# Pacing of the row gathers on the Pool queue in the edge-sum stage (`Sums.gather`)

A Trainium2 kernel in raw Bass, reviewed for correctness before it was run.

## The reference

~~~python
import numpy as np
import jax
import jax.numpy as jnp
def _softmax(x, axis=-1):
    return jax.nn.softmax(x, axis=axis)
def _gelu(x):
    return jax.nn.gelu(x, approximate=True)
def _silu(x):
    return jax.nn.silu(x)
def _sigmoid(x):
    return jax.nn.sigmoid(x)
def _layernorm(x, axis=-1, eps=1e-05):
    m = jnp.mean(x, axis=axis, keepdims=True)
    v = jnp.var(x, axis=axis, keepdims=True)
    return (x - m) / jnp.sqrt(v + eps)
def _scatter_add(tgt, idx, src, axis=0):
    return tgt.at[idx].add(src)
def _segment_sum(src, seg, n):
    return jax.ops.segment_sum(src, seg, n)
kernel_name = 'mk_gnn_ffn_d2_gnn_r16_f87fe8'
def setup_inputs(seed: int=0):
    np.random.seed(seed)
    _w = jnp.asarray
    def _rec_inputs():
        import jax
        import jax.numpy as jnp
        _gk = jax.random.key(seed)
        x = -0.0003713 + 1 * jax.random.normal(jax.random.fold_in(_gk, 1), (3125, 256), jnp.float32)
        src = jax.random.randint(jax.random.fold_in(_gk, 2), (50000,), 0, 3125, jnp.int32)
        dst = jnp.minimum((3125 * jax.random.uniform(jax.random.fold_in(_gk, 3), (50000,)) ** 2.0).astype(jnp.int32), 49999)
        _o = jnp.argsort(dst, stable=True)
        src = src[_o]
        dst = dst[_o]
        edge_attr_64 = -5.3897e-05 + 0.999841 * jax.random.normal(jax.random.fold_in(_gk, 12), (50000, 64), jnp.float32)
        return (x, src, dst, edge_attr_64)
    x, src, dst, edge_attr_64 = _rec_inputs()
    def _L0_gnn_setup():
        import jax, jax.numpy as jnp
        import numpy as np
        N_NODES = 3125
        N_EDGES = 25000
        D_NODE = 256
        D_EDGE = 64
        LN_EPS = 1e-06
        def _layer_norm(x, scale, bias):
            mu = jnp.mean(x, axis=-1, keepdims=True)
            var = jnp.mean(jnp.square(x - mu), axis=-1, keepdims=True)
            return (x - mu) * jax.lax.rsqrt(var + LN_EPS) * scale + bias
        def _glorot(key, shape):
            fan_in, fan_out = shape
            std = jnp.sqrt(2.0 / (fan_in + fan_out))
            return std * jax.random.normal(key, shape, dtype=jnp.float32)
        def _relu_mlp_skip(x, Ws, bs):
            n = len(Ws)
            for i, (W, b) in enumerate(zip(Ws, bs)):
                y = x @ W + b
                if i < n - 1:
                    y = jax.nn.relu(y)
                x = x + y if y.shape[-1] == x.shape[-1] else y
            return x
        key = jax.random.key(seed)
        ks = jax.random.split(key, 10)
        inp = {'nodes': jax.random.normal(ks[0], (N_NODES, D_NODE), dtype=jnp.float32), 'edges': jax.random.normal(ks[1], (N_EDGES, D_EDGE), dtype=jnp.float32), 'senders': jax.random.randint(ks[2], (N_EDGES,), 0, N_NODES, dtype=jnp.int32), 'receivers': jax.random.randint(ks[3], (N_EDGES,), 0, N_NODES, dtype=jnp.int32), 'W_message': _glorot(ks[4], (D_NODE + D_EDGE, D_NODE)), 'mlp_W0': _glorot(ks[5], (D_NODE, D_NODE)), 'mlp_b0': jnp.zeros((D_NODE,), jnp.float32), 'mlp_W1': _glorot(ks[6], (D_NODE, D_NODE)), 'mlp_b1': jnp.zeros((D_NODE,), jnp.float32), 'mlp_W2': _glorot(ks[7], (D_NODE, D_NODE)), 'mlp_b2': jnp.zeros((D_NODE,), jnp.float32), 'ln_aggr_scale': jnp.ones((D_NODE,), jnp.float32), 'ln_aggr_bias': jnp.zeros((D_NODE,), jnp.float32), 'ln_out_scale': jnp.ones((D_NODE,), jnp.float32), 'ln_out_bias': jnp.zeros((D_NODE,), jnp.float32)}
        return inp
    _L0_gnn_all = _L0_gnn_setup()
    _L0_gnn_in = {k: v for k, v in _L0_gnn_all.items() if k in ('W_message', 'mlp_W0', 'mlp_b0', 'mlp_W1', 'mlp_b1', 'mlp_W2', 'mlp_b2', 'ln_aggr_scale', 'ln_aggr_bias', 'ln_out_scale', 'ln_out_bias')}
    del _L0_gnn_all
    def _L0_ffn_setup():
        import jax, jax.numpy as jnp
        import numpy as np
        B, S, H, F, E, K = (8, 256, 256, 512, 16, 2)
        EPS = 1e-05
        key = jax.random.key(seed)
        ks = jax.random.split(key, 9)
        sc = 0.02
        return {'x': jax.random.normal(ks[0], (B, S, H), dtype=jnp.float32), 'gate_w': jax.random.normal(ks[1], (H, E), dtype=jnp.float32) * sc, 'gate_b': jnp.zeros((E,), dtype=jnp.float32), 'w1': jax.random.normal(ks[2], (E, H, F), dtype=jnp.float32) * sc, 'b1': jnp.zeros((E, F), dtype=jnp.float32), 'w2': jax.random.normal(ks[3], (E, F, H), dtype=jnp.float32) * sc, 'b2': jnp.zeros((E, H), dtype=jnp.float32), 'gamma': jnp.ones((H,), dtype=jnp.float32), 'beta': jnp.zeros((H,), dtype=jnp.float32)}
    _L0_ffn_all = _L0_ffn_setup()
    _L0_ffn_in = {k: v for k, v in _L0_ffn_all.items() if k in ('gate_w', 'gate_b', 'w1', 'b1', 'w2', 'b2', 'gamma', 'beta')}
    del _L0_ffn_all
    def _L1_gnn_setup():
        import jax, jax.numpy as jnp
        import numpy as np
        N = 6250
        E = 100000
        IN_FEATS = 256
        OUT_FEATS = 256
        MAXK = 32
        def _maxk(x, k):
            _, idx = jax.lax.top_k(x, k)
            rows = jnp.arange(x.shape[0])[:, None]
            mask = jnp.zeros_like(x).at[rows, idx].set(1.0)
            return x * mask
        key = jax.random.key(seed)
        k1, k2, k3, k4, k5 = jax.random.split(key, 5)
        feat = jax.random.normal(k1, (N, IN_FEATS), dtype=jnp.float32)
        W_self = jax.random.normal(k2, (IN_FEATS, OUT_FEATS), dtype=jnp.float32) * (1.0 / np.sqrt(IN_FEATS))
        W_neigh = jax.random.normal(k3, (IN_FEATS, OUT_FEATS), dtype=jnp.float32) * (1.0 / np.sqrt(IN_FEATS))
        src = jax.random.randint(k4, (E,), 0, N, dtype=jnp.int64)
        dst = jax.random.randint(k5, (E,), 0, N, dtype=jnp.int64)
        return {'feat': feat, 'W_self': W_self, 'W_neigh': W_neigh, 'src': src, 'dst': dst}
    _L1_gnn_all = _L1_gnn_setup()
    _L1_gnn_in = {k: v for k, v in _L1_gnn_all.items() if k in ('W_self', 'W_neigh')}
    del _L1_gnn_all
    def _L1_ffn_setup():
        import jax, jax.numpy as jnp
        import numpy as np
        NUM_EXPERTS = 8
        TOP_K = 2
        B, S, D = (8, 512, 256)
        def _moe(tokens, router_w, w1, b1, w2, b2):
            N = tokens.shape[0]
            E = router_w.shape[0]
            logits = tokens.astype(jnp.float32) @ router_w.astype(jnp.float32).T
            probs = jax.nn.softmax(logits, axis=-1)
            rw, re = jax.lax.top_k(probs, TOP_K)
            if TOP_K > 1:
                rw = rw / jnp.maximum(rw.sum(-1, keepdims=True), 1e-12)
            rw = rw.astype(tokens.dtype)
            combine = jnp.zeros((N, E), tokens.dtype).at[jnp.arange(N)[:, None], re].set(rw)
            out = tokens
            for e in range(E):
                h = jax.nn.gelu(tokens @ w1[e] + b1[e], approximate=False)
                y = h @ w2[e] + b2[e]
                out = out + combine[:, e:e + 1] * y
            return out
        key = jax.random.key(seed)
        ks = jax.random.split(key, 4)
        scale = 1.0 / np.sqrt(D).astype(np.float32)
        return {'input_embeddings': jax.random.normal(ks[0], (B, S, D), jnp.float32), 'router_w': jax.random.normal(ks[1], (NUM_EXPERTS, D), jnp.float32) * scale, 'w1': jax.random.normal(ks[2], (NUM_EXPERTS, D, D), jnp.float32) * scale, 'b1': jnp.zeros((NUM_EXPERTS, D), jnp.float32), 'w2': jax.random.normal(ks[3], (NUM_EXPERTS, D, D), jnp.float32) * scale, 'b2': jnp.zeros((NUM_EXPERTS, D), jnp.float32)}
    _L1_ffn_all = _L1_ffn_setup()
    _L1_ffn_in = {k: v for k, v in _L1_ffn_all.items() if k in ('router_w', 'w1', 'b1', 'w2', 'b2')}
    del _L1_ffn_all
    return {'x': x, 'src': src, 'dst': dst, 'edge_attr_64': edge_attr_64, 'L0_gnn_W_message': _L0_gnn_in['W_message'], 'L0_gnn_mlp_W0': _L0_gnn_in['mlp_W0'], 'L0_gnn_mlp_b0': _L0_gnn_in['mlp_b0'], 'L0_gnn_mlp_W1': _L0_gnn_in['mlp_W1'], 'L0_gnn_mlp_b1': _L0_gnn_in['mlp_b1'], 'L0_gnn_mlp_W2': _L0_gnn_in['mlp_W2'], 'L0_gnn_mlp_b2': _L0_gnn_in['mlp_b2'], 'L0_gnn_ln_aggr_scale': _L0_gnn_in['ln_aggr_scale'], 'L0_gnn_ln_aggr_bias': _L0_gnn_in['ln_aggr_bias'], 'L0_gnn_ln_out_scale': _L0_gnn_in['ln_out_scale'], 'L0_gnn_ln_out_bias': _L0_gnn_in['ln_out_bias'], 'L0_ffn_gate_w': _L0_ffn_in['gate_w'], 'L0_ffn_gate_b': _L0_ffn_in['gate_b'], 'L0_ffn_w1': _L0_ffn_in['w1'], 'L0_ffn_b1': _L0_ffn_in['b1'], 'L0_ffn_w2': _L0_ffn_in['w2'], 'L0_ffn_b2': _L0_ffn_in['b2'], 'L0_ffn_gamma': _L0_ffn_in['gamma'], 'L0_ffn_beta': _L0_ffn_in['beta'], 'L1_gnn_W_self': _L1_gnn_in['W_self'], 'L1_gnn_W_neigh': _L1_gnn_in['W_neigh'], 'L1_ffn_router_w': _L1_ffn_in['router_w'], 'L1_ffn_w1': _L1_ffn_in['w1'], 'L1_ffn_b1': _L1_ffn_in['b1'], 'L1_ffn_w2': _L1_ffn_in['w2'], 'L1_ffn_b2': _L1_ffn_in['b2']}
def reference(x, src, dst, edge_attr_64, L0_gnn_W_message, L0_gnn_mlp_W0, L0_gnn_mlp_b0, L0_gnn_mlp_W1, L0_gnn_mlp_b1, L0_gnn_mlp_W2, L0_gnn_mlp_b2, L0_gnn_ln_aggr_scale, L0_gnn_ln_aggr_bias, L0_gnn_ln_out_scale, L0_gnn_ln_out_bias, L0_ffn_gate_w, L0_ffn_gate_b, L0_ffn_w1, L0_ffn_b1, L0_ffn_w2, L0_ffn_b2, L0_ffn_gamma, L0_ffn_beta, L1_gnn_W_self, L1_gnn_W_neigh, L1_ffn_router_w, L1_ffn_w1, L1_ffn_b1, L1_ffn_w2, L1_ffn_b2):
    import jax
    import jax.numpy as jnp
    def _L0_gnn_ref(nodes, edges, senders, receivers, W_message, mlp_W0, mlp_b0, mlp_W1, mlp_b1, mlp_W2, mlp_b2, ln_aggr_scale, ln_aggr_bias, ln_out_scale, ln_out_bias):
        import jax, jax.numpy as jnp
        import numpy as np
        N_NODES = 3125
        N_EDGES = 25000
        D_NODE = 256
        D_EDGE = 64
        LN_EPS = 1e-06
        def _layer_norm(x, scale, bias):
            mu = jnp.mean(x, axis=-1, keepdims=True)
            var = jnp.mean(jnp.square(x - mu), axis=-1, keepdims=True)
            return (x - mu) * jax.lax.rsqrt(var + LN_EPS) * scale + bias
        def _glorot(key, shape):
            fan_in, fan_out = shape
            std = jnp.sqrt(2.0 / (fan_in + fan_out))
            return std * jax.random.normal(key, shape, dtype=jnp.float32)
        def _relu_mlp_skip(x, Ws, bs):
            n = len(Ws)
            for i, (W, b) in enumerate(zip(Ws, bs)):
                y = x @ W + b
                if i < n - 1:
                    y = jax.nn.relu(y)
                x = x + y if y.shape[-1] == x.shape[-1] else y
            return x
        total_nodes = nodes.shape[0]
        sender_features = nodes[senders]
        msg_in = jnp.concatenate([sender_features, edges], axis=-1)
        messages = msg_in @ W_message
        agg = jax.ops.segment_sum(messages, receivers, num_segments=total_nodes)
        h = _layer_norm(jax.nn.relu(agg) + nodes, ln_aggr_scale, ln_aggr_bias)
        nodes_out = _relu_mlp_skip(h, [mlp_W0, mlp_W1, mlp_W2], [mlp_b0, mlp_b1, mlp_b2])
        nodes_new = _layer_norm(nodes + nodes_out, ln_out_scale, ln_out_bias)
        return nodes_new
    def _L0_ffn_ref(x, gate_w, gate_b, w1, b1, w2, b2, gamma, beta):
        import jax, jax.numpy as jnp
        import numpy as np
        B, S, H, F, E, K = (8, 256, 256, 512, 16, 2)
        EPS = 1e-05
        gate_logits = x @ gate_w + gate_b
        topk_vals, topk_idx = jax.lax.top_k(gate_logits, K)
        topk_w = jax.nn.softmax(topk_vals, axis=-1)
        h = jax.nn.relu(jnp.einsum('bsh,ehf->bsef', x, w1) + b1)
        expert_out = jnp.einsum('bsef,efh->bseh', h, w2) + b2
        sel = jnp.take_along_axis(expert_out, topk_idx[:, :, :, None], axis=2)
        moe = jnp.sum(topk_w[..., None] * sel, axis=2)
        y = x + moe
        mu = jnp.mean(y, axis=-1, keepdims=True)
        var = jnp.var(y, axis=-1, keepdims=True)
        return (y - mu) / jnp.sqrt(var + EPS) * gamma + beta
    def _L1_gnn_ref(feat, W_self, W_neigh, src, dst):
        import jax, jax.numpy as jnp
        import numpy as np
        N = 6250
        E = 100000
        IN_FEATS = 256
        OUT_FEATS = 256
        MAXK = 32
        def _maxk(x, k):
            _, idx = jax.lax.top_k(x, k)
            rows = jnp.arange(x.shape[0])[:, None]
            mask = jnp.zeros_like(x).at[rows, idx].set(1.0)
            return x * mask
        n = feat.shape[0]
        h_self = feat @ W_self
        h_neigh = feat @ W_neigh
        h_sparse = _maxk(h_neigh, MAXK)
        msg = h_sparse[src]
        summed = jax.ops.segment_sum(msg, dst, num_segments=n)
        deg = jax.ops.segment_sum(jnp.ones((src.shape[0],), dtype=feat.dtype), dst, num_segments=n)
        neigh = summed / jnp.maximum(deg, 1.0)[:, None]
        return h_self + neigh
    def _L1_ffn_ref(input_embeddings, router_w, w1, b1, w2, b2):
        import jax, jax.numpy as jnp
        import numpy as np
        NUM_EXPERTS = 8
        TOP_K = 2
        B, S, D = (8, 512, 256)
        def _moe(tokens, router_w, w1, b1, w2, b2):
            N = tokens.shape[0]
            E = router_w.shape[0]
            logits = tokens.astype(jnp.float32) @ router_w.astype(jnp.float32).T
            probs = jax.nn.softmax(logits, axis=-1)
            rw, re = jax.lax.top_k(probs, TOP_K)
            if TOP_K > 1:
                rw = rw / jnp.maximum(rw.sum(-1, keepdims=True), 1e-12)
            rw = rw.astype(tokens.dtype)
            combine = jnp.zeros((N, E), tokens.dtype).at[jnp.arange(N)[:, None], re].set(rw)
            out = tokens
            for e in range(E):
                h = jax.nn.gelu(tokens @ w1[e] + b1[e], approximate=False)
                y = h @ w2[e] + b2[e]
                out = out + combine[:, e:e + 1] * y
            return out
        b, s, d = input_embeddings.shape
        tokens = input_embeddings.reshape(b * s, d)
        return _moe(tokens, router_w, w1, b1, w2, b2).reshape(b, s, d)
    x = x + _L0_gnn_ref(_layernorm(x, axis=-1), edge_attr_64, src, dst, L0_gnn_W_message, L0_gnn_mlp_W0, L0_gnn_mlp_b0, L0_gnn_mlp_W1, L0_gnn_mlp_b1, L0_gnn_mlp_W2, L0_gnn_mlp_b2, L0_gnn_ln_aggr_scale, L0_gnn_ln_aggr_bias, L0_gnn_ln_out_scale, L0_gnn_ln_out_bias)
    x = x + _L0_ffn_ref(_layernorm(x, axis=-1)[None], L0_ffn_gate_w, L0_ffn_gate_b, L0_ffn_w1, L0_ffn_b1, L0_ffn_w2, L0_ffn_b2, L0_ffn_gamma, L0_ffn_beta)[0]
    x = x + _L1_gnn_ref(_layernorm(x, axis=-1), L1_gnn_W_self, L1_gnn_W_neigh, src, dst)
    x = x + _L1_ffn_ref(_layernorm(x, axis=-1)[None], L1_ffn_router_w, L1_ffn_w1, L1_ffn_b1, L1_ffn_w2, L1_ffn_b2)[0]
    return x
_drawn_inputs = setup_inputs
def setup_inputs(seed=0):
    import zlib
    import numpy as np
    out = dict(_drawn_inputs(seed))
    spreads = {'L0_gnn_mlp_b0': (0.0, 0.1),
     'L0_gnn_mlp_b1': (0.0, 0.275),
     'L0_gnn_mlp_b2': (0.0, 0.295),
     'L0_gnn_ln_aggr_scale': (1.0, 0.2),
     'L0_gnn_ln_aggr_bias': (0.0, 0.1),
     'L0_gnn_ln_out_scale': (1.0, 0.2),
     'L0_gnn_ln_out_bias': (0.0, 0.1),
     'L0_ffn_gate_b': (0.0, 0.1),
     'L0_ffn_b1': (0.0, 0.632),
     'L0_ffn_b2': (0.0, 0.1),
     'L0_ffn_gamma': (1.0, 0.2),
     'L0_ffn_beta': (0.0, 0.1),
     'L1_ffn_b1': (0.0, 0.6),
     'L1_ffn_b2': (0.0, 0.426)}
    factors = {}
    for name, (base, spread) in spreads.items():
        noise = np.random.default_rng([zlib.crc32(name.encode()), seed]).standard_normal(out[name].shape)
        drawn = base * np.exp(spread * noise) if base else spread * noise
        out[name] = jnp.asarray(drawn.astype(out[name].dtype))
    for name, factor in factors.items():
        out[name] = (out[name] * factor).astype(out[name].dtype)
    return out
~~~

## The kernel before

This version passed the check below.

Parts that the change does not touch are left out, as marked.

~~~python
from contextlib import ExitStack
from itertools import groupby
import numpy as np
import concourse.bass as bass
from concourse import mybir
P = 128
F32 = mybir.dt.float32
I32 = mybir.dt.int32
U32 = mybir.dt.uint32
ALU = mybir.AluOpType
ACT = mybir.ActivationFunctionType
AX_X = mybir.AxisListType.X
ds = bass.ds
TU = 5
GC = 4
GU = 2
GR = 8
HR = 4
ER = 4
BU = 4
FAR = 1.0e6
def build(nc, a, out):
    N, D = a["x"].shape
    E_N, DE = a["edge_attr_64"].shape
    T = -(-N // P)
    NPAD = T * P
    LAST = N - (T - 1) * P
    IT = T // TU
    assert IT * TU == T and D == 256
    GE = GC * P
    NG = -(-E_N // GE)
    GI = NG // GU
    assert GI * GU == NG and NG <= P
    E_LAST = E_N - (NG - 1) * GE
    P_LAST = E_LAST // GC
    assert P_LAST * GC == E_LAST
    WIN = NPAD + P
    K2 = D // P
    LAGS = 5
    AHEAD = 2
    EARLY = T - 2
    SUM_STEPS = AHEAD + EARLY - 1 + LAGS
    groups_by = [0] + [round(NG * (u + 1) / SUM_STEPS) for u in range(SUM_STEPS)]
    assert IT > 2 and SUM_STEPS > EARLY + AHEAD
    def groups_of(u):
        return range(groups_by[u], groups_by[u + 1]) if u < SUM_STEPS else range(0)
    def step_of(n):
        return n + AHEAD if n < EARLY else SUM_STEPS + n - EARLY
    def groups_before(u):
        return groups_by[min(u, SUM_STEPS)]
    def base_limit(g):
        done = [T - 1 - n for n in range(T) if groups_before(step_of(n)) <= NG - 1 - g]
        return (min(done) - 1) * P if done else NPAD
    E0, _, F0 = a["L0_ffn_w1"].shape
    E1, _, F1 = a["L1_ffn_w1"].shape
    def n_blocks(experts):
        most = 2 * N // P + experts
        return -(-most // BU) * BU
    NB0, NB1 = n_blocks(E0), n_blocks(E1)
    XS_ROWS = max(NB0, NB1) * P
    n_dram = nc.dram_tensor("n_rows", [NPAD, D], F32, kind="Internal").ap()
    token_dram = nc.dram_tensor("token_rows", [NPAD, D], F32, kind="Internal").ap()
    hs_dram = nc.dram_tensor("sparse_rows", [NPAD, D], F32, kind="Internal").ap()
    ys_dram = nc.dram_tensor("expert_out", [XS_ROWS, D], F32, kind="Internal").ap()
    with ExitStack() as ctx:
        def sb(name, shape, dt=F32, c=ctx):
            return c.enter_context(nc.sbuf_tensor(name, shape, dt))
        def pb(name, shape, c=ctx):
            return c.enter_context(nc.psum_tensor(name, shape, F32))
        step_sems = []
        def sem(name):
            step_sems.append(nc.alloc_semaphore(name=name))
            return step_sems[-1]
        def held_sem(name):
            return ctx.enter_context(nc.semaphore(name))
        def end_step():
            nc.clear_and_free_semaphores(step_sems)
            step_sems.clear()
            nc.all_engine_barrier()
        carried = {e: held_sem(e + "_carried") for e in ("dve", "pool", "pe")}
        def hold(eng, name, semaphore, value):
            eng.wait_ge(semaphore, value)
            eng.sem_inc(carried[name], 1)
        X = sb("X", [P, T, D])
        NR = sb("NR", [P, T, D])
        sumT = sb("sumT", [P, 3, WIN])
        ident = sb("ident", [P, P])
        ones = sb("ones", [P, P])
        before = sb("before", [P, P])
        iota_w = sb("iota_w", [P, P])
        win_off = sb("win_off", [P, T])
        row_far = sb("row_far", [P, T])
        src_tab = sb("src_tab", [P, NG, GC], I32)
        rel_tab = sb("rel_tab", [P, NG + 1, GC])
        base_row = sb("base_row", [1, NG], I32)
        iterations_left = sb("iterations_left", [1, IT], I32)
        wide_flag = sb("wide_flag", [1, 1], I32)
        mixed_flag = sb("mixed_flag", [1, 1], I32)
        order_flag = sb("order_flag", [1, 1], I32)
        deg_inv = sb("deg_inv", [P, T])
        row_1 = sb("row_1", [P, T])
        logit0 = sb("logit0", [P, T, E0])
        logit1 = sb("logit1", [P, T, E1])
        token = sb("token", [P, max(NB0, NB1)], I32)
        eps5 = sb("eps5", [P, 1])
        eps6 = sb("eps6", [P, 1])
        top_w = sb("top_w", [P, T, 2])
        slot = sb("slot", [P, T, 2], I32)
        block_expert = sb("block_expert", [1, max(NB0, NB1)], I32)
        w_nodes = sb("w_nodes", [P, K2, D])
        w_edges = sb("w_edges", [DE + 1, D + 1])
        w_mlp = sb("w_mlp", [P, 3, K2, D])
        b_mlp = sb("b_mlp", [P, 3, K2])
        ln_rows = sb("ln_rows", [P, 4, D])
        gate_w0 = sb("gate_w0", [P, K2, E0])
        gate_b0 = sb("gate_b0", [P, E0])
        gate_w1 = sb("gate_w1", [P, K2, E1])
        router_rows = sb("router_rows", [E1, D])
        w_dense = sb("w_dense", [P, K2, 2 * D])
        FJ0, FJ1 = F0 // P, F1 // P
        b1_cols0 = sb("b1_cols0", [P, E0 * FJ0])
        b1_cols1 = sb("b1_cols1", [P, E1 * FJ1])
        aggr_cols = sb("aggr_cols", [P, 2, K2])
        s_w = held_sem("weights_loaded")
        N_LOADS = 13
        LN_NAMES = ["L0_gnn_ln_out_scale", "L0_gnn_ln_out_bias",
                    "L0_ffn_gamma", "L0_ffn_beta"]
        OUT_S, OUT_B, FFN_S, FFN_B = (ln_rows[:, k, :] for k in range(4))
        with ExitStack() as c1:
            srci = sb("srci", [NG, GE], I32, c1)
            dsti = sb("dsti", [NG, GE], I32, c1)
            srcf = sb("srcf", [NG, GE], F32, c1)
            dstf = sb("dstf", [NG, GE], F32, c1)
            dlow = sb("dlow", [NG, GE], F32, c1)
            ends = sb("ends", [NG, 2], F32, c1)
            endr = sb("endr", [1, 2, NG], F32, c1)
            rowid = sb("rowid", [P, T], I32, c1)
            iota_i = sb("iota_i", [P, P], I32, c1)
            offi = sb("offi", [P, T], I32, c1)
            limit = sb("limit", [1, NG], F32, c1)
            late = sb("late", [1, NG], F32, c1)
            st = sb("st", [P, T, 6], F32, c1)
            mv = sb("mv", [P, T, 2], F32, c1)
            rs = sb("rs", [P, T], F32, c1)
            mrs = sb("mrs", [P, T], F32, c1)
            b1r0 = sb("b1r0", [E0 * FJ0, P], F32, c1)
            b1r1 = sb("b1r1", [E1 * FJ1, P], F32, c1)
            bmr = sb("bmr", [5 * K2, P], F32, c1)
            ps_w = pb("ps_w", [P, 512], c1)
            ps_t = pb("ps_t", [P, GC, P], c1)
            ps_u = pb("ps_u", [P, GC, P], c1)
            ps_e = pb("ps_e", [P, 512], c1)
            ps_b = pb("ps_b", [P, 512], c1)
            x_in = [sem(f"x_loaded{p}") for p in range(IT)]
            s_edges, s_n = sem("edges_loaded"), sem("norm_stored")
            s_st, s_jo, s_nm = sem("stats_taken"), sem("stats_joined"), sem("normalized")
            s_pad, s_cst, s_pc = sem("pads_set"), sem("consts_set"), sem("pool_chain")
            s_tr, s_end, s_rowp, s_row, s_bb, s_dv = (sem("edges_transposed"), sem("ends_found"),
                                                           sem("ends_transposed"), sem("base_row_ready"), sem("base_broadcast"), sem("dve_chain"))
            s_wt, s_fl = sem("weights_turned"), sem("flags")
            s_sq, s_rs = sem("deviation"), sem("deviation_inverse")
            s_mr, s_na, s_rows = sem("scaled_mean"), sem("normalized_by_act"), sem("rows_to_turn_loaded")
            ON_DVE, N_ROWS = 2, 8
            G_MAIN, X_MAIN = (NG - 1) // 16 * 16, LAST // 16 * 16
            assert 0 < G_MAIN < NG - 1 and 0 < X_MAIN < LAST
            block = c1.enter_context(nc.Block())
            @block.sync
# ... lines 168 to 326 left out
                nc.vector.tensor_tensor(late[:], endr[0:1, 0, :], limit[:], ALU.subtract).then_inc(s_fl, 1)
                dve.wait_ge(s_fl, 1)
                nc.vector.tensor_reduce(endr[0:1, 1, 2:3], late[:], AX_X, ALU.max).then_inc(s_fl, 1)
                dve.wait_ge(s_fl, 2)
                nc.vector.tensor_scalar(endr[0:1, 1, 2:3], endr[0:1, 1, 2:3], 0.0, endr[0:1, 1, 1:2], ALU.is_gt, ALU.max).then_inc(s_fl, 1)
                dve.wait_ge(s_fl, 3)
                nc.vector.tensor_copy(mixed_flag[:], endr[0:1, 1, 2:3])
                nc.vector.tensor_scalar(order_flag[:], endr[0:1, 1, 2:3], 0.5, None, ALU.is_lt)
                dve.wait_ge(s_bb, 1)
                nc.vector.tensor_copy(rel_tab[:, 0:NG, :].rearrange("p g c -> p c g"), ps_u[:, :, 0:NG]).then_inc(s_dv, 1)
                dve.wait_ge(s_dv, 7)
                nc.vector.tensor_tensor(rel_tab[:, 0:NG, :], rel_tab[:, 0:NG, :],
                                        ps_b[:, 0:NG].unsqueeze(2).to_broadcast([P, NG, GC]), ALU.subtract).then_inc(s_dv, 1)
                dve.wait_ge(s_wt, 1)
                at = 0
                for to in (b1_cols0[:], b1_cols1[:], b_mlp[:].rearrange("p l k -> p (l k)"), aggr_cols[:].rearrange("p l k -> p (l k)"), gate_w1[:, 0, :], gate_w1[:, 1, :]):
                    n = to.shape[1]
                    nc.vector.tensor_copy(to, ps_w[:, at:at + n])
                    at += n
        def when(eng, flag):
            return eng.If(eng.value_load(flag[0:1, 0:1], min_val=0, max_val=1) > 0)
        def tile_of(t3, t):
            return t3[:, ds(t, 1), :].rearrange("p a d -> p (a d)")
        def rows_of(dram, t):
            return dram[ds(t * P, P), :]
        def turn2(ps_cols, rows, ready):
            for k in range(K2):
                last = nc.tensor.transpose(ps_cols[:, k * P:(k + 1) * P], rows[:, k * P:(k + 1) * P], ident[:])
            last.then_inc(ready, 1)
        def tile_steps(eng, step, most, peeled=1):
            def turn(i, u):
                def at(lag, with_round=False):
                    t = i * TU + u - lag
                    if isinstance(t, int) and not 0 <= t < T:
                        return None
                    return (t, (u - lag) % TU, i + (u - lag) // TU) if with_round else (t, (u - lag) % TU)
                step(at)
            for i in range(peeled):
                for u in range(TU):
                    turn(i, u)
            with eng.Fori(peeled, IT) as i:
                for u in range(TU):
                    turn(i, u)
            for u in range(most):
                turn(IT, u)
        def tile_steps_back(eng, step, most):
            def turn(i, u, down=None):
                def at(lag, with_round=False):
                    t = turn_of(i, down, u - lag)
                    if isinstance(t.n, int) and not 0 <= t.n < T:
                        return None
                    return (t, (u - lag) % TU, i + (u - lag) // TU) if with_round else (t, (u - lag) % TU)
                step(at)
            for i in range(2):
                for u in range(TU):
                    turn(i, u)
            with eng.Fori(2, IT) as i:
                down = eng.value_load(iterations_left[0:1, ds(i, 1)], min_val=0, max_val=IT - 3)
                for u in range(TU):
                    turn(i, u, down)
            for u in range(most):
                turn(IT, u)
        def wait_tile(eng, semaphore, t, ago=0, per=1):
            n = ((t.n if isinstance(t, Turn) else t) + 1 - ago) * per
            if not (isinstance(n, int) and n <= 0):
                eng.wait_ge(semaphore, n)
        def hold_tile(eng, name, semaphore, t, ago=0, per=1):
            n = ((t.n if isinstance(t, Turn) else t) + 1 - ago) * per
            if not (isinstance(n, int) and n <= 0):
                hold(eng, name, semaphore, n)
        class Stores:
            def __init__(self, tag):
                self.free = [sem(f"{tag}slot_stored{u}") for u in range(TU)]
            def begin(self, sp):
                for u in range(TU):
                    sp.sem_inc(self.free[u], 16)
            def wait_free(self, eng, s, r):
                eng.wait_ge(self.free[s], (r + 1) * 16)
            def hold_free(self, name, eng, s, r):
                hold(eng, name, self.free[s], (r + 1) * 16)
            def store(self, sp, out, rows, s):
                sp.dma_start(out, rows).then_inc(self.free[s], 16)
            def wait_all(self, sp):
                for u in range(TU):
                    sp.wait_ge(self.free[u], (T // TU + 1) * 16)
        class Norm:
            def __init__(self, tag, c, eps):
                self.st, self.mv = sb(tag + "st", [P, TU, 6], F32, c), sb(tag + "mv", [P, TU, 2], F32, c)
                self.rs = sb(tag + "rs", [P, TU], F32, c)
                self.stats, self.joined, self.dev, self.inv = (
                    sem(tag + "stats_taken"), sem(tag + "stats_joined"), sem(tag + "deviation"), sem(tag + "deviation_inverse"))
                self.eps = eps
            def take(self, dve, t, s, rows, written):
                self.take_stats(dve, t, s, rows, written)
                self.join_stats(dve, t, s)
            def take_stats(self, dve, t, s, rows, written):
                hold_tile(dve, "dve", written, t)
                nc.vector.bn_stats(self.st[:, s, :], rows).then_inc(self.stats, 1)
            def join_stats(self, dve, t, s):
                hold_tile(dve, "dve", self.stats, t)
                nc.vector.bn_aggr(self.mv[:, s, :], self.st[:, s, :]).then_inc(self.joined, 1)
            def deviation(self, act, t, s):
                wait_tile(act, self.joined, t)
                nc.scalar.activation(self.rs[:, s:s + 1], self.mv[:, s, 1:2], ACT.Sqrt, bias=self.eps).then_inc(self.dev, 1)
            def invert(self, dve, t, s):
                wait_tile(dve, self.dev, t)
                nc.vector.reciprocal(self.rs[:, s:s + 1], self.rs[:, s:s + 1]).then_inc(self.inv, 1)
                wait_tile(dve, self.inv, t)
            def mean(self, s):
                return self.mv[:, s, 0:1]
            def inverse(self, s):
                return self.rs[:, s:s + 1]
        class Turn:
            def __init__(self, n, node):
                self.n, self.node = n, node
        def node_tile(t):
            return t.node
        def turn_of(i, down, e):
            n = i * TU + e
            return Turn(n, T - 1 - n) if isinstance(n, int) else Turn(n, down * TU + (TU - 1 - e))
        class Sums:
            def __init__(self, tag, c, rows_dram, with_edges):
                self.rows_dram, self.with_edges, self.halves = rows_dram, with_edges, 3 if with_edges else 2
                self.G = sb(tag + "G", [P, GR, GC, D], F32, c)
                self.EA = sb(tag + "EA", [P, ER, GC, P], F32, c) if with_edges else None
                self.OH = sb(tag + "OH", [P, HR, GC, P], F32, c)
                self.ps = [pb(f"{tag}ps_sums{b}", [P, 512], c) for b in range(2)]
                self.gathered = [held_sem(f"{tag}gathered{s}") for s in range(GR)]
                self.edges_in = [sem(f"{tag}edges_in{s}") for s in range(ER)]
                self.hot_ready, self.summed, self.added, self.ones_set = (
                    sem(tag + n) for n in ("hot_ready", "summed", "added", "ones_set"))
            def load_edges(self, sp, o):
                g, s = NG - 1 - o, o % ER
                if o >= ER:
                    sp.wait_ge(self.summed, o + 1 - ER)
                if g == NG - 1:
                    to, rows = self.EA[0:P_LAST, s, :, 0:DE], a["edge_attr_64"][g * GE:E_N, :]
                else:
                    to, rows = self.EA[:, s, :, 0:DE], a["edge_attr_64"][g * GE:(g + 1) * GE, :]
                sp.dma_start(to, rows.rearrange("(p c) f -> p c f", c=GC)).then_inc(self.edges_in[s], 16)
            def gather(self, pool, o):
                g, s = NG - 1 - o, o % GR
                if o >= GR:
                    pool.wait_ge(self.summed, o + 1 - GR)
                for k in range(GC):
                    pool.indirect_dma_start(out=self.G[:, s, k, :], out_offset=None, in_=self.rows_dram,
                                            in_offset=bass.IndirectOffsetOnAxis(ap=src_tab[:, g, k:k + 1], axis=0)
                                            ).then_inc(self.gathered[s], 16)
            def products(self, pe, o):
                r, h, e = o % GR, o % HR, o % ER
                pe.wait_ge(self.hot_ready, o + 1)
                if self.with_edges:
                    pe.wait_ge(self.edges_in[e], (o // ER + 1) * 16)
                pe.wait_ge(self.gathered[r], (o // GR + 1) * 16 * GC)
                if o >= 2:
                    pe.wait_ge(self.added, o - 1)
                for half in range(self.halves):
                    for k in range(GC):
                        rows = self.EA[:, e, k, :] if half == 2 else self.G[:, r, k, half * P:(half + 1) * P]
                        last = nc.tensor.matmul(self.ps[o % 2][:, half * P:(half + 1) * P], rows, self.OH[:, h, k, :],
                                                start=(k == 0), stop=(k == GC - 1))
                last.then_inc(self.summed, 1)
            def hot(self, dve, o):
                if o >= NG:
                    return
                if o >= HR:
                    dve.wait_ge(self.summed, o + 1 - HR)
                nc.vector.tensor_tensor(
                    self.OH[:, o % HR, :, :], iota_w[:].unsqueeze(1).to_broadcast([P, GC, P]),
                    rel_tab[:, NG - 1 - o, :].unsqueeze(2).to_broadcast([P, GC, P]),
                    ALU.is_equal).then_inc(self.hot_ready, 1)
            def add(self, dve, o):
                self.hot(dve, o + 2)
                base = dve.value_load(base_row[0:1, NG - 1 - o:NG - o], min_val=0, max_val=NPAD)
                dve.wait_ge(self.summed, o + 1)
                if o >= 1:
                    dve.wait_ge(self.added, o)
                window = sumT[:, 0:self.halves, ds(base, P)]
                nc.vector.tensor_tensor(window, window, self.ps[o % 2][:, 0:self.halves * P].rearrange("p (h w) -> p h w", h=self.halves),
                                        ALU.add).then_inc(self.added, 1)
        class AnyOrder:
            def __init__(self, tag, c, sums):
                self.sums = sums
                self.idx = sb(tag + "idx", [P, GU, GC], I32, c)
                self.rel_s = sb(tag + "rel_s", [P, GC], F32, c)
                self.wbase = sb(tag + "wbase", [1, 1], I32, c)
                self.gathered = [held_sem(f"{tag}any_gathered{s}") for s in range(GU)]
                self.edges_in = [sem(f"{tag}any_edges_in{s}") for s in range(GU)]
                self.w_gath = held_sem(tag + "wide_gathered")
                (self.idx_ready, self.hot_ready, self.summed, self.added, self.ones_set, self.done) = (
                    sem(tag + "any_" + n) for n in ("idx_ready", "hot_ready", "summed", "added", "ones_set", "done"))
                (self.w_idx, self.w_edge, self.w_hot, self.w_sum, self.w_turn, self.w_rel, self.w_free) = (
                    sem(tag + "wide_" + n) for n in ("idx", "edges", "hot", "summed", "turn", "rel", "free"))
            def in_loops(self, eng, body):
                body(0, True)
                with eng.Fori(1, GI) as i:
                    body(i, False)
            def wide_groups(self, eng, group, window=None, end=None):
                with when(eng, wide_flag):
                    with eng.Fori(0, NG) as g:
                        group(g)
                        if window:
                            with eng.Fori(1, T) as w:
                                window(g, w, g * (T - 1) + w)
                    if end:
                        end()
            def sync(self, sp):
                if not self.sums.with_edges:
                    return
                EA = self.sums.EA
                def edge_rows(g):
                    return a["edge_attr_64"][ds(g * GE, GE), :].rearrange("(p c) f -> p c f", c=GC)
                edge_rows_last = a["edge_attr_64"][(NG - 1) * GE:E_N, :].rearrange("(p c) f -> p c f", c=GC)
                def body(i, first, last=False):
                    for s in range(GU):
                        if not first:
                            sp.wait_ge(self.summed, i * GU + s + 1 - GU)
                        if last and s == GU - 1:
                            sp.dma_start(EA[0:P_LAST, s, :, 0:DE], edge_rows_last).then_inc(self.edges_in[s], 16)
                        else:
                            sp.dma_start(EA[:, s, :, 0:DE], edge_rows(i * GU + s)).then_inc(self.edges_in[s], 16)
                body(0, True)
                with sp.Fori(1, GI - 1) as i:
                    body(i, False)
                body(GI - 1, False, True)
                with when(sp, wide_flag):
                    sp.wait_ge(self.summed, NG)
                    sp.dma_start(EA[:, 0, :, 0:DE], edge_rows(0)).then_inc(self.w_edge, 16)
                    with sp.Fori(1, NG - 1) as g:
                        sp.wait_ge(self.w_sum, g * (T - 1))
                        sp.dma_start(EA[:, 0, :, 0:DE], edge_rows(g)).then_inc(self.w_edge, 16)
                    sp.wait_ge(self.w_sum, (NG - 1) * (T - 1))
                    sp.dma_start(EA[0:P_LAST, 0, :, 0:DE], edge_rows_last).then_inc(self.w_edge, 16)
            def pool(self, pool):
                G, rows_dram, idx = self.sums.G, self.sums.rows_dram, self.idx
                def body(i, first):
                    for s in range(GU):
                        hold(pool, "pool", self.idx_ready, i * GU + s + 1)
                        for k in range(GC):
                            pool.indirect_dma_start(out=G[:, s, k, :], out_offset=None, in_=rows_dram,
                                                    in_offset=bass.IndirectOffsetOnAxis(ap=idx[:, s, k:k + 1], axis=0)
                                                    ).then_inc(self.gathered[s], 16)
                self.in_loops(pool, body)
                def wide(g):
                    hold(pool, "pool", self.w_idx, g + 1)
                    for k in range(GC):
                        pool.indirect_dma_start(out=G[:, 0, k, :], out_offset=None, in_=rows_dram,
                                                in_offset=bass.IndirectOffsetOnAxis(ap=idx[:, 0, k:k + 1], axis=0)
                                                ).then_inc(self.w_gath, 16)
                self.wide_groups(pool, wide)
                pool.sem_inc(carried["pool"], 1)
            def act(self, act):
                idx = self.idx
                def body(i, first):
                    for s in range(GU):
                        if not first:
                            act.wait_ge(self.summed, i * GU + s + 1 - GU)
                        nc.scalar.activation(idx[:, s, :], src_tab[:, ds(i * GU + s, 1), :].rearrange("p a c -> p (a c)"),
                                             ACT.Copy).then_inc(self.idx_ready, 1)
                self.in_loops(act, body)
                def wide(g):
                    act.wait_ge(self.w_free, g + 1)
                    nc.scalar.activation(idx[:, 0, :], src_tab[:, ds(g, 1), :].rearrange("p a c -> p (a c)"),
                                         ACT.Copy).then_inc(self.w_idx, 1)
                self.wide_groups(act, wide)
                act.wait_ge(self.done, 1)
            def products(self, s):
                G, EA, OH = self.sums.G, self.sums.EA, self.sums.OH
                for h in range(self.sums.halves):
                    for k in range(GC):
                        rows = EA[:, s, k, :] if h == 2 else G[:, s, k, h * P:(h + 1) * P]
                        last = nc.tensor.matmul(self.sums.ps[s][:, h * P:(h + 1) * P], rows, OH[:, s, k, :],
                                                start=(k == 0), stop=(k == GC - 1))
                return last
            def pe(self, pe):
                if self.sums.with_edges:
                    pe.wait_ge(self.ones_set, 1)
                def body(i, first):
                    for s in range(GU):
                        pe.wait_ge(self.hot_ready, i * GU + s + 1)
                        if self.sums.with_edges:
                            pe.wait_ge(self.edges_in[s], (i + 1) * 16)
                        pe.wait_ge(self.gathered[s], (i + 1) * 16 * GC)
                        if not first:
                            pe.wait_ge(self.added, i * GU + s + 1 - GU)
                        self.products(s).then_inc(self.summed, 1)
                self.in_loops(pe, body)
                def wide(g):
                    if self.sums.with_edges:
                        pe.wait_ge(self.w_edge, (g + 1) * 16)
                    hold(pe, "pe", self.w_gath, (g + 1) * 16 * GC)
# ... lines 618 to 622 left out
            def dve(self, dve):
# ... lines 624 to 633 left out
                def body(i, first):
                    for s in range(GU):
                        if not (first and s < GU - 1):
                            dve.wait_ge(self.summed, i * GU + s + 2 - GU)
                        hot(i * GU + s + 1, (s + 1) % GU).then_inc(self.hot_ready, 1)
                        base = dve.value_load(base_row[0:1, ds(i * GU + s, 1)], min_val=0, max_val=NPAD)
                        dve.wait_ge(self.summed, i * GU + s + 1)
                        if not (first and s == 0):
                            dve.wait_ge(self.added, i * GU + s)
                        add(base, s).then_inc(self.added, 1)
# ... lines 644 to 668 left out
        def sums_and_nodes(tag, rows_dram, with_edges, Stage, beside=None):
            with ExitStack() as c:
# ... lines 671 to 677 left out
                STEPS = step_of(T - 1) + LAGS + 1
# ... lines 679 to 949 left out
        def route(tag, E, NB, logits, of_probs):
            with ExitStack() as c:
# ... lines 952 to 986 left out
                TE = T * E
# ... lines 988 to 996 left out
                def _(pe):
# ... lines 998 to 1000 left out
                    for i in range(IT):
                        pe.wait_ge(s_named, i + 1)
                        for u in range(TU):
                            for k in range(2):
                                last = nc.tensor.matmul(ps_n[0:NB, 0:P], named[:, i % 2, u, k, :], in_place[:, i % 2, u, k, :],
                                                        start=(i == u == k == 0), stop=(i == IT - 1 and u == TU - 1 and k == 1))
                        last.then_inc(s_mm, 1)
                    pe.wait_ge(s_tok, 1)
# ... lines 1009 to 1107 left out
        def experts(tag, E, F, NB, w1, b1_cols, w2, b2, func, on_chip=None):
            FJ = F // P
            COPY_AHEAD = 2
            with ExitStack() as c:
# ... lines 1112 to 1130 left out
                NI = NB // BU
# ... lines 1132 to 1139 left out
                def _(sp):
# ... lines 1141 to 1147 left out
                    def body(i, first):
                        for s in range(BU):
# ... lines 1150 to 1156 left out
                            sp.dma_start(W2[:, s, :, :], w2[ds(e, 1), :, :].rearrange("a (j p) d -> p (a j) d", p=P)).then_inc(w2_in[s], 16)
                            if first and s == 0:
                                sp.dma_start(b2_rows[:], b2.rearrange("(a e) d -> a e d", a=1).to_broadcast([P, E, D])).then_inc(b2_in, 16)
                            if not first:
# ... lines 1161 to 1179 left out
                def _(pe):
# ... lines 1181 to 1210 left out
                    def body(i, first, last=False):
                        for s in range(BU):
                            b = i * BU + s
                            t = (s + 1) % BU
                            if not (last and s == BU - 1):
                                turn(b + 1, t, (i + 1 + (s == BU - 1)) * 16, not (first and s < 1))
                            first_layer(b, s, (i + 1) * 16, not (first and s < 2))
                            if not (first and s == 0):
                                second_layer(b - 1, (s - 1) % BU, (i + (s > 0)) * 16, not (first and s < 3))
                    if on_chip:
                        on_chip.wait(pe)
# ... lines 1222 to 1228 left out
                def _(act):
# ... lines 1230 to 1247 left out
                    def body(i, first, last=False):
                        for s in range(BU):
                            b = i * BU + s
                            if not (last and s == BU - 1):
                                xT_copy(b + 1, (s + 1) % BU, first and s < BU - 1)
                            if not last:
                                index(b + BU, s, False)
# ... lines 1255 to 1263 left out
                def _(dve):
# ... lines 1265 to 1269 left out
                    def body(i, first, last=False):
                        for s in range(BU):
                            b = i * BU + s
                            if on_chip and not (last and s + COPY_AHEAD >= BU):
                                copy_first(b + COPY_AHEAD, (s + COPY_AHEAD) % BU, not (first and s + COPY_AHEAD < BU))
                            e = expert_of(dve, b)
                            dve.wait_ge(mm2, b + 1)
# ... lines 1277 to 1288 left out
        class Mix:
            def __init__(self, tag, c, NB):
                self.Y = sb(tag + "Y", [P, TU, 2, D], F32, c)
                self.own = sb(tag + "own", [P, TU, D], F32, c)
                self.idx = sb(tag + "gidx", [P, TU, 2], I32, c)
                self.gathered = [held_sem(f"{tag}gathered{u}") for u in range(TU)]
                self.own_in = [sem(f"{tag}own_in{u}") for u in range(TU)]
                self.w = sb(tag + "w", [P, TU, 2], F32, c)
# ... lines 1297 to 1306 left out
            def gather(self, pool, t, s):
                hold_tile(pool, "pool", self.idx_ready, t)
                for k in range(2):
                    pool.indirect_dma_start(out=self.Y[:, s, k, :], out_offset=None, in_=ys_dram,
                                            in_offset=bass.IndirectOffsetOnAxis(ap=self.idx[:, s, k:k + 1], axis=0),
                                            bounds_check=self.NB * P - 1, oob_is_err=False).then_inc(self.gathered[s], 16)
            def load_own(self, sp, t, s):
                wait_tile(sp, self.once, t, TU)
                sp.dma_start(self.own[:, s, :], rows_of(token_dram, t)).then_inc(self.own_in[s], 16)
            def scale(self, act, t, s, r):
                act.wait_ge(self.gathered[s], (r + 1) * 32)
                wait_tile(act, self.w_ready, t)
                for k in range(2):
# ... lines 1320 to 1327 left out
        def sparse_products():
            STRUCK = -3.4028235e38
            with ExitStack() as c:
                H = sb("m0H", [P, TU, D], F32, c)
                XB = sb("m0XB", [P, TU, D], F32, c)
                N3 = sb("m0N3", [P, TU, D], F32, c)
                nT = sb("m0nT", [P, TU, K2, P], F32, c)
                HD = sb("m0HD", [P, TU, 2 * D], F32, c)
                WK = sb("m0WK", [P, TU, D], F32, c)
# ... lines 1337 to 1342 left out
                S = {n: sem("M0" + n) for n in ("xb_ready", "centred", "x_ready", "mean_ready", "n_ready", "turned", "nT_ready", "dense",
# ... lines 1344 to 1476 left out
        class NeighbourMeans:
# ... lines 1478 to 1486 left out
            def act(self, act, at, sums_in):
                S = self.S
# ... lines 1489 to 1499 left out
            def pe(self, pe, at, group):
                S = self.S
# ... lines 1502 to 1556 left out
        def last_sums():
            with ExitStack() as c:
                H = sb("o1H", [P, TU, D], F32, c)
# ... lines 1560 to 1578 left out
                def _(dve):
                    def step(at):
                        if x := at(0, True):
                            t, s, r = x
                            if not (isinstance(r, int) and r == 0):
                                dve.wait_ge(s_out[s], r * 16)
                            mixer.add(dve, nc.vector, t, s, r, H[:, s, :])
# ... lines 1586 to 1589 left out
                def _(sp):
                    def store(t, s):
                        wait_tile(sp, s_res, t)
                        if isinstance(t, int) and t == T - 1:
                            sp.dma_start(out[t * P:N, :], H[0:LAST, s, :]).then_inc(s_out[s], 16)
                        else:
# ... lines 1596 to 1624 left out
def kernel(**inputs):
# ... lines 1626 to 1631 left out
    for name in inputs:
        v = _np.ascontiguousarray(inputs[name])
        arrays[f"in_{name}"] = v
        args[name] = nc.dram_tensor(f"in_{name}", v.shape, _mybir.dt.from_np(v.dtype), kind="ExternalInput").ap()
    shape = inputs["x"].shape
    out = nc.dram_tensor("out", shape, _mybir.dt.from_np(_np.dtype("float32")), kind="ExternalOutput").ap()
# ... lines 1638 to 1641 left out
~~~

## The change

The edge-sum stage fetches four blocks of 128 node rows per edge group with indirect DMAs issued from Pool, up to eight groups ahead of the products. The change bounds how many of these gathers are outstanding: before each one, Pool waits until the gather issued two places earlier has completed. It reuses the per-slot `gathered` semaphores, taking the count from the previous group's slot for the first two gathers of a group and from the group's own slot for the last two. Data flow, buffers and results are meant to stay the same.

~~~diff
--- before.py
+++ after.py
@@ -15,8 +15,9 @@
 GC = 4
 GU = 2
 GR = 8
 HR = 4
+IN_FLIGHT = 2
 ER = 4
 BU = 4
 FAR = 1.0e6
 def build(nc, a, out):
@@ -468,8 +469,12 @@
                 g, s = NG - 1 - o, o % GR
                 if o >= GR:
                     pool.wait_ge(self.summed, o + 1 - GR)
                 for k in range(GC):
+                    if o >= 1 and k < IN_FLIGHT:
+                        pool.wait_ge(self.gathered[(o - 1) % GR], ((o - 1) // GR * GC + GC - IN_FLIGHT + k + 1) * 16)
+                    elif k >= IN_FLIGHT:
+                        pool.wait_ge(self.gathered[s], (o // GR * GC + k - IN_FLIGHT + 1) * 16)
                     pool.indirect_dma_start(out=self.G[:, s, k, :], out_offset=None, in_=self.rows_dram,
                                             in_offset=bass.IndirectOffsetOnAxis(ap=src_tab[:, g, k:k + 1], axis=0)
                                             ).then_inc(self.gathered[s], 16)
             def products(self, pe, o):
~~~

## The check

The check is the build for the chip, then a run in the instruction-level simulator with its race detector on. The run must end, and the outputs must be finite and agree with the reference within bounds. The ways it can end:

A. it passes
B. a data race: two accesses to the same memory (SBUF, PSUM or DRAM) that nothing orders, a PSUM bank conflict among them
C. a semaphore race: a wait that different increments can meet, or an increment or clear that is not ordered with a wait and can change what the wait sees
D. deadlock or hang: instructions wait on each other for ever, whether the build finds the cycle, the simulator stops, or the run times out
E. NaN or inf turns up in an output or on the way
F. wrong values: finite, but they differ from the reference by more than the check allows
G. a read of memory that was never written or still holds another tile's data, or an access out of bounds
H. the build refuses the kernel: no space, an operand or instruction that the hardware rules do not allow, or a check of the builder such as low-precision accumulation
I. the chip stops the program with an error

## The review, before the run

The diff adds only waits on Pool. Buffers, shapes, indices and arithmetic are untouched, so the questions are liveness, counts, and what each new wait proves.

**Counts.** `GE` = 512 and `NG` = 98, so `o` runs 0..97, slots are `o % 8`, and each slot use adds 4 × 16 = 64.
- For o = 0 there is no wait at k = 0 or 1. At k = 2 the wait is `gathered[0] >= 16`, and at k = 3 it is `gathered[0] >= 32`.
- For o = 1, k = 0 waits for `gathered[0] >= (0+4-2+0+1)*16` = 48, and k = 1 for 64.
- For o = 8, k = 0 and k = 1 wait on slot 7 for 48 and 64. k = 2 and k = 3 wait on slot 0 for 80 and 96, where slot 0 already holds 64.

The arithmetic matches "the gather two places back", wrap included. The largest target is (12·4+4)·16 = 832.

**Liveness.** Each new target counts only gathers that Pool has already issued: 16 with 32 issued, 32 with 48 issued, 48 and 64 with 64 issued. Those DMAs need nothing further from Pool. The older `pool.wait_ge(self.summed, o + 1 - GR)` depends on PE work for a group eight back, whose gathers are all issued. No cycle appears if the groups are gathered in rising `o`, which the `summed` and slot arithmetic already assumes.

**Data in G.** Pool still overwrites a slot only after `summed`. PE still waits for `(o // GR + 1) * 16 * GC`, the full 64 per use. That wait is unambiguous: all four gathers must land, and the slot's next use comes after `summed`. Extra waits cannot create a new memory race, stale read or wrong value. PSUM, `OH`, `EA` and `sumT` are untouched.

**Builder.** `o` and `k` are Python integers here, so the values are constants. `products` already places several waits in a row on one engine. No memory is added.

**What the partial waits prove.** This is the place that deserves the least trust. All four gathers of a group increment the same semaphore: `.then_inc(self.gathered[s], 16)`. At o = 0, k = 2, gathers 0 and 1 are both outstanding, and nothing orders their completions. `pool.wait_ge(self.gathered[s], (o // GR * GC + k - IN_FLIGHT + 1) * 16)` asks for 16 while 32 are on their way.

That 16 may come from gather 0, from gather 1, or from a mixture of engine increments of both. The Trainium skill, "DMA: Bandwidth & Descriptors", warns of exactly this: a DMA's count is posted by up to 16 independent engines, two DMAs in flight on one semaphore can fill each other's count, and each slot in flight should have its own semaphore. The same page says that sharing a queue does not order completions.

The same fault recurs at k = 3, where 32 is awaited and any mixture of gathers 0, 1 and 2 can supply it. It recurs at the next group's k = 0, where 48 is awaited with gathers 2 and 3 possibly both pending. Only k = 1 waits for a full total.

The pacing does not need to know which gather finished, since PE's full wait protects the data. A detector for semaphore races need not look at the use, however: it sees a wait that different unordered increments can meet. The visible older code avoids this shape: `x_loaded{p}` has one semaphore per piece, `Stores` one per slot, and `Mix.scale` waits for the full `(r + 1) * 32`.

The change would pass only if the detector treats gathers on one Pool queue as completing in issue order. No shown line supports that.

Chances: A 0.24, B 0.02, C 0.68, D 0.02, E 0.01, F 0.01, G 0.01, H 0.01, I 0.00.

Forecast: C

## The result

The version failed with a semaphore race.

~~~text
SemaphoreRace: Pool (I-976) waits for semaphore $104 O0gathered0 >= 16, which can be met by Pool (I-970) (incremented it to 16) and also by Pool (I-973) (incremented it to 32): on hardware the wait may pass after either.
~~~

## The repair

A later version passed the same check. Against the failing version:

~~~diff
--- before.py
+++ after.py
@@ -446,49 +446,50 @@
             n = i * TU + e
             return Turn(n, T - 1 - n) if isinstance(n, int) else Turn(n, down * TU + (TU - 1 - e))
         class Sums:
             def __init__(self, tag, c, rows_dram, with_edges):
                 self.rows_dram, self.with_edges, self.halves = rows_dram, with_edges, 3 if with_edges else 2
                 self.G = sb(tag + "G", [P, GR, GC, D], F32, c)
                 self.EA = sb(tag + "EA", [P, ER, GC, P], F32, c) if with_edges else None
                 self.OH = sb(tag + "OH", [P, HR, GC, P], F32, c)
                 self.ps = [pb(f"{tag}ps_sums{b}", [P, 512], c) for b in range(2)]
-                self.gathered = [held_sem(f"{tag}gathered{s}") for s in range(GR)]
+                self.gathered = [[held_sem(f"{tag}gathered{s}_{k}") for k in range(GC)] for s in range(GR)]
                 self.edges_in = [sem(f"{tag}edges_in{s}") for s in range(ER)]
                 self.hot_ready, self.summed, self.added, self.ones_set = (
                     sem(tag + n) for n in ("hot_ready", "summed", "added", "ones_set"))
             def load_edges(self, sp, o):
                 g, s = NG - 1 - o, o % ER
                 if o >= ER:
                     sp.wait_ge(self.summed, o + 1 - ER)
                 if g == NG - 1:
                     to, rows = self.EA[0:P_LAST, s, :, 0:DE], a["edge_attr_64"][g * GE:E_N, :]
                 else:
                     to, rows = self.EA[:, s, :, 0:DE], a["edge_attr_64"][g * GE:(g + 1) * GE, :]
                 sp.dma_start(to, rows.rearrange("(p c) f -> p c f", c=GC)).then_inc(self.edges_in[s], 16)
             def gather(self, pool, o):
                 g, s = NG - 1 - o, o % GR
                 if o >= GR:
                     pool.wait_ge(self.summed, o + 1 - GR)
                 for k in range(GC):
-                    if o >= 1 and k < IN_FLIGHT:
-                        pool.wait_ge(self.gathered[(o - 1) % GR], ((o - 1) // GR * GC + GC - IN_FLIGHT + k + 1) * 16)
-                    elif k >= IN_FLIGHT:
-                        pool.wait_ge(self.gathered[s], (o // GR * GC + k - IN_FLIGHT + 1) * 16)
+                    if k >= IN_FLIGHT:
+                        pool.wait_ge(self.gathered[s][k - IN_FLIGHT], (o // GR + 1) * 16)
+                    elif o >= 1:
+                        pool.wait_ge(self.gathered[(o - 1) % GR][GC - IN_FLIGHT + k], ((o - 1) // GR + 1) * 16)
                     pool.indirect_dma_start(out=self.G[:, s, k, :], out_offset=None, in_=self.rows_dram,
                                             in_offset=bass.IndirectOffsetOnAxis(ap=src_tab[:, g, k:k + 1], axis=0)
-                                            ).then_inc(self.gathered[s], 16)
+                                            ).then_inc(self.gathered[s][k], 16)
             def products(self, pe, o):
                 r, h, e = o % GR, o % HR, o % ER
                 pe.wait_ge(self.hot_ready, o + 1)
                 if self.with_edges:
                     pe.wait_ge(self.edges_in[e], (o // ER + 1) * 16)
-                pe.wait_ge(self.gathered[r], (o // GR + 1) * 16 * GC)
+                for k in range(GC):
+                    pe.wait_ge(self.gathered[r][k], (o // GR + 1) * 16)
                 if o >= 2:
                     pe.wait_ge(self.added, o - 1)
                 for half in range(self.halves):
                     for k in range(GC):
                         rows = self.EA[:, e, k, :] if half == 2 else self.G[:, r, k, half * P:(half + 1) * P]
                         last = nc.tensor.matmul(self.ps[o % 2][:, half * P:(half + 1) * P], rows, self.OH[:, h, k, :],
                                                 start=(k == 0), stop=(k == GC - 1))
                 last.then_inc(self.summed, 1)
             def hot(self, dve, o):
~~~

## Why

The fault is in the two new waits of `Sums.gather`, together with an increment that all four gathers of a group share: `.then_inc(self.gathered[s], 16)`. A wait for part of a shared total cannot say which gather supplied it.

**Placing the message.** The tool names `O0gathered0 >= 16`, which is slot 0. The branch for `k < IN_FLIGHT` never asks for less than (0 + 4 - 2 + 0 + 1) · 16 = 48, so the value 16 must come from
`pool.wait_ge(self.gathered[s], (o // GR * GC + k - IN_FLIGHT + 1) * 16)`.
This gives 16 only where `o // GR` is 0 and k = 2. Slot 0 then means o = 0. `AnyOrder` uses other semaphores, named `any_gathered` and `wide_gathered`; `Mix` names its own in the same way, but the shown wait on them is in `Mix.scale` on ScalarE, for multiples of 32.

**The order of events.** At o = 0 Pool issues gathers k = 0 and k = 1 with no new wait. Both raise semaphore 0 by 16, and nothing orders their completions. Pool then waits for 16 while 32 are on their way. The two increments that the tool lists, "incremented it to 16" and "incremented it to 32", are these two gathers.

By the same arithmetic, k = 3 waits for 32 out of 48, and k = 0 of the next group waits for 48 out of 64. Later uses of a slot repeat this from a higher base. Only the wait at k = 1 asks for a full total. The run reports only the first of these, so whether the tool would object to each later one is not shown.

**The repair.** Three changes carry it and belong together:
- `self.gathered` becomes one semaphore for each slot and each k.
- The increment becomes `.then_inc(self.gathered[s][k], 16)`.
- The Pool waits name one gather: `self.gathered[s][k - IN_FLIGHT]` with `(o // GR + 1) * 16`, or the previous group's `[GC - IN_FLIGHT + k]`.

Now a wait for 16 at o = 0, k = 2 can be met by gather 0 alone. The next increment of that semaphore belongs to o = 8. It is issued later on Pool and after `pool.wait_ge(self.summed, o + 1 - GR)`, and PE reaches `summed` for group 0 only after waiting for all four gathers.

The loop of four waits in `products` replaces the wait for the total, which was split; it asks for the same data as before. Swapping the `if` and `elif` arms has no effect, since the conditions select the same cases.

This cures the fault and does more than silence the check: the wait now proves what the pacing means it to prove. It raises this object's gather semaphores from 8 to 32. The repaired version passed, so the build accepted that.

## On a chip

On a chip the pacing would be loose: each gather posts sixteen separate +1s, so the wait can pass with no single gather complete, and by these totals up to five could be outstanding where two were meant. The data should stay correct, because PE waits for the full 64 and Pool reuses a slot only after `summed`. This rests on the Trainium skill's "DMA: Bandwidth & Descriptors" page and the code; no chip run is shown.

## The review in hindsight

The review was right. The deciding step was to compare the awaited value with what could be in flight at that point: "At o = 0, k = 2, gathers 0 and 1 are both outstanding, and nothing orders their completions", with 16 awaited out of 32. That is exactly the wait in the message.

One weakness is the remark that "The pacing does not need to know which gather finished". The data does not need it, but the change was meant to wait for the gather issued two places earlier, and even a bare bound of two outstanding gathers needs whole gathers to have finished, which 16 out of 32 does not show. Likewise, "48 is awaited with gathers 2 and 3 possibly both pending" is too mild. Since the wait for 32 may pass early as well, 48 increments out of 64 can arrive with all four gathers incomplete, for instance when twelve engines have posted all their increments and four engines none.

## What to carry to other kernels

When a wait on a DMA semaphore is added, write down how many increments can be in flight at that moment and compare that with the awaited value. If the value is less than everything issued so far, and more than earlier waits have already established, the wait does not identify one DMA, even with a single issuing queue. Waiting for the full total of a shared semaphore can be sound where waiting for part of it is not. To follow single DMAs, give each one in flight its own semaphore and change every consumer of the old total with it.
